# A change to a kernel

A Trainium2 kernel in raw Bass. Each change is traced through the code before it is run; then its result is given, and at the end why.

## The inputs

The reference program's inputs, by name, type and shape:

~~~text
L0_attn_x: float32 [8, 512, 128]
L0_attn_Wq: float32 [128, 128]
L0_attn_Wk: float32 [128, 128]
L0_attn_Wv: float32 [128, 128]
L0_ffn_Wqkv: float32 [6, 128, 3072]
L0_ffn_q_scale: float32 [6, 64]
L0_ffn_k_scale: float32 [6, 64]
L0_ffn_Wo: float32 [6, 1024, 128]
L0_ffn_ln_g: float32 [6, 128]
L0_ffn_ln_b: float32 [6, 128]
L0_ffn_W1: float32 [6, 128, 682]
L0_ffn_b1: float32 [6, 682]
L0_ffn_W2: float32 [6, 341, 128]
L0_ffn_b2: float32 [6, 128]
~~~

## The kernel

This version passes the check below. Parts that the changes do not touch are left out, as marked.

~~~python
from contextlib import ExitStack
import numpy as np
import concourse.bass as bass
from concourse import mybir
F32 = mybir.dt.float32
BF16 = mybir.dt.bfloat16
I32 = mybir.dt.int32
ALU = mybir.AluOpType
ACT = mybir.ActivationFunctionType
AX = mybir.AxisListType
P = 128
B, N, C = 8, 512, 128
T = N // P
EPS = 1e-5
GH, GD = 16, 8
# ... lines 16 to 23 left out
        self.sem, self.per = sem, per
    def at(self, batch, n):
        assert 1 <= n <= self.per
        return batch * self.per + self.per + n
    def before(self, batch):
        return batch * self.per + self.per
def rsqrt(eng, y, x, t, magic, steps, batch, n):
    eng.scalar_tensor_tensor(y.bitcast(I32), x.bitcast(I32), -0.5, magic, ALU.mult, ALU.add).then_inc(steps.sem, 1)
    for i in range(3):
        eng.wait_ge(steps.sem, steps.at(batch, n + 3 * i + 1))
        eng.tensor_tensor(t, y, x, ALU.mult).then_inc(steps.sem, 1)
        eng.wait_ge(steps.sem, steps.at(batch, n + 3 * i + 2))
        eng.scalar_tensor_tensor(t, t, -0.5, y, ALU.mult, ALU.mult).then_inc(steps.sem, 1)
        eng.wait_ge(steps.sem, steps.at(batch, n + 3 * i + 3))
        eng.scalar_tensor_tensor(y, t, 1.5, y, ALU.add, ALU.mult).then_inc(steps.sem, 1)
    eng.wait_ge(steps.sem, steps.at(batch, n + RSQRT_LINKS))
# ... lines 40 to 44 left out
        self.sem, self.per = sem, per
    def at(self, batch, n):
        assert 1 <= n <= self.per and batch >= 0
        return batch * self.per + n
# ... lines 49 to 51 left out
def global_attention_part(nc, x_dram, w_dram, rope_dram, ident_dram, X, sum_dram, parts_dram, maxes_dram, d):
    with ExitStack() as ctx:
        sb = lambda n, s, d=F32: ctx.enter_context(nc.sbuf_tensor(n, s, d))
        ps = lambda n, s, d=F32: ctx.enter_context(nc.psum_tensor(n, s, d))
        sem = lambda n: ctx.enter_context(nc.semaphore(n))
        tally = lambda n, per: Tally(sem("ga_" + n), per)
# ... lines 58 to 62 left out
        ident = sb("ga_ident", [P, P])
# ... lines 64 to 95 left out
        centre = sb("ga_centre", [P, P])
# ... lines 97 to 109 left out
        consts, va_set, ks_set = sem("ga_consts"), sem("ga_va_set"), sem("ga_ks_set")
# ... lines 111 to 134 left out
        where = {}
# ... lines 136 to 140 left out
        def fold_views(layer, part):
            k, f = layer % 2, s_ps[:, 0:2] if layer < EARLY else f_ps[:, where["fold", layer, part]]
# ... lines 143 to 146 left out
        def _(sp):
# ... lines 148 to 151 left out
            sp.dma_start(ident[:], ident_dram).then_inc(ident_in, 16)
            sp.dma_start(w[:], w_dram).then_inc(consts, 16)
            sp.dma_start(rope[:], rope_dram).then_inc(consts, 16)
# ... lines 155 to 157 left out
            sp.dma_start(centre[:], d["centre"]).then_inc(vec_loaded, 16)
# ... lines 159 to 171 left out
            def stack(n, i):
# ... lines 173 to 177 left out
                dst = (qs, ks)[i]
                for z in range(2):
                    for j, term in enumerate(TERMS):
                        at = 64 * z + GD * j
                        src = parts_dram[n, :, i, term[i]].rearrange("(hp z d) n -> z d hp n", z=2, d=GD)
                        sp.dma_start(dst[at:at + GD, n % 3], src[z]).then_inc(stacked[n % 3].sem, 16)
# ... lines 184 to 188 left out
            def take_maxima(n, h):
# ... lines 190 to 192 left out
                src = maxes_dram[n, h].rearrange("c (hp z t) n -> z c hp (t n)", z=2, t=T)
                for z in range(2):
                    sp.dma_start(qs[64 * z + KROWS:64 * z + AROWS, n % 3, 4 * h:4 * h + 4], src[z]).then_inc(m_rows[h].sem, 16)
# ... lines 196 to 209 left out
        def _(pe):
            pe.wait_ge(ident_in, 16)
            ring = {"used": 0, "freed": [None, None]}
            def slot(name, freed_by, value):
                k = where[name] = ring["used"] % 2
                if ring["freed"][k] is not None:
                    last, count = ring["freed"][k]
                    pe.wait_ge(last.sem, count)
                ring["freed"][k] = (freed_by, value)
                ring["used"] += 1
                return k
            def turn_tokens(b):
                pe.wait_ge(normed.sem, normed.at(b, T))
                k = slot(("x", b), x_done, x_done.at(b, 1))
                for t in range(T):
                    last = pe.transpose(f_ps[:, k, 0, t * P:(t + 1) * P], xn[:, b % 4, t], ident[:])
                last.then_inc(lt_ready.sem, 1)
            def project(n, i):
                if n is None:
                    return
                if n == 0 and i == 0:
                    pe.wait_ge(consts, 32)
# ... lines 232 to 234 left out
                if z == 0:
                    slot(("proj", n, side), prod_done, prod_done.at(n, 2 * side + 2))
                pe.matmul(f_ps[:, where["proj", n, side], z, :], w[:, i, :], X[:, n, 1:1 + N], start=True, stop=True).then_inc(proj_ready.sem, 1)
            def values(n):
                if n is None:
                    return
                if n == 0:
                    pe.wait_ge(consts, 32)
                pe.wait_ge(x_done.sem, x_done.at(n, 1))
                k = slot(("v", n), v_ready, v_ready.at(n, 1))
# ... lines 245 to 247 left out
            def first(n, i):
# ... lines 249 to 253 left out
                k = slot(("first", n, i), max_done, max_done.at(n, i + 1))
# ... lines 255 to 258 left out
            def transposed_maxima(n, h):
# ... lines 260 to 262 left out
                k = slot(("maxima", n, h), neg_done, neg_done.at(n, h + 1))
                pe.matmul(f_ps[0:MH, k, 0, 0:P], mx[:, h].rearrange("p a z t -> p (a z t)"), ident[:], start=True, stop=True).then_inc(mt_ready.sem, 1)
# ... lines 265 to 278 left out
            def meet(n, q, half):
# ... lines 280 to 291 left out
                for c in range(4):
                    last = pe.matmul(pv_ps[32 * c:32 * c + 32, lo:lo + N // 2], va[:, n % 3, kt, 4 * j + c, :], pt[:, (QUADS * n + q) % 3, c, lo:lo + N // 2],
                                     start=(kt == 0 and half == 0), stop=(kt == T - 1), skip_group_check=True)
                if half:
                    last.then_inc(pv_done.sem, 1)
            def out(n, j):
# ... lines 298 to 300 left out
                k = slot(("out", n, j), out_steps, out_steps.at(n, 2 * j + 2))
                for t in range(T):
                    last = pe.transpose(f_ps[:, k, 0, t * P:(t + 1) * P], os[:, j % 2, t * P:(t + 1) * P], ident[:])
                last.then_inc(ot_ready.sem, 1)
            def fold(n, i):
# ... lines 306 to 311 left out
                if layer >= EARLY and part < 3:
                    slot(("fold", layer, kind), late_taken, late_taken.at(layer - EARLY, kind + 1))
                elif part < 3 and i:
                    pe.wait_ge(early_taken.sem, 3 * layer + part)
                f = s_ps[:, 0:2] if layer < EARLY else f_ps[:, where["fold", layer, kind]]
# ... lines 317 to 321 left out
                elif part == 2:
# ... lines 323 to 325 left out
                    pe.matmul(f[:, 0, :], centre[:], gained[:, 0:N], start=True, stop=True)
                    pe.matmul(f[:, 1, 0:2 * P], centre[:], gained[:, N:N + 2 * P], start=True, stop=True)
                else:
                    pe.matmul(f[:, 1, 2 * P:2 * P + 2 * NC_], ident[:], pvec[:, layer, 2:2 + 2 * NC_], start=True, stop=False, skip_group_check=True)
                    for c in range(2 * NC_):
                        last = pe.matmul(f[:, 1, 2 * P + c:2 * P + c + 1], raw_1[:, k, c, :], pvec[:, layer, 1:2], start=False, stop=True, skip_group_check=True)
# ... lines 332 to 361 left out
        def _(dve):
# ... lines 363 to 369 left out
            def normalise(g):
                lo, hi = (T * x for x in GROUPS_LN[g])
                dve.wait_ge(x_in[g], 16)
                for i in range(lo, hi):
                    last = dve.bn_stats(stats[:, i, :], xt[:, i // T, i % T, :])
                last.then_inc(ln_steps.sem, 1)
                dve.wait_ge(ln_steps.sem, ln_steps.at(g, 1))
                for i in range(lo, hi):
                    last = dve.bn_aggr(mv[:, i, :], stats[:, i, :])
                last.then_inc(ln_steps.sem, 1)
                dve.wait_ge(ln_steps.sem, ln_steps.at(g, 2))
                dve.tensor_scalar(var[:, lo:hi], mv[:, lo:hi, 1], EPS, None, ALU.add).then_inc(ln_steps.sem, 1)
                dve.wait_ge(ln_steps.sem, ln_steps.at(g, 3))
                rsqrt(dve, rstd[:, lo:hi], var[:, lo:hi], tmp[:, lo:hi], magic[:].to_broadcast([P, hi - lo]), ln_steps, g, 3)
# ... lines 384 to 388 left out
            def products(n, *tiles):
                if n is None:
                    return
                for i in tiles:
                    side, z = i // 2, i % 2
                    if n == 0 and i == 0:
                        dve.wait_ge(consts, 32)
                    dve.wait_ge(proj_ready.sem, proj_ready.at(n, i + 1))
                    if n and z == 0:
                        dve.wait_ge(full_ready.sem, full_ready.at(n - 1, 6 * side + 1))
                    dve.tensor_tensor(prod[:, i, :], f_ps[:, where["proj", n, side], z, :], rope[:, z, :], ALU.mult).then_inc(prod_done.sem, 1)
            def maxima(n, *pairs):
                if n is None:
                    return
                for i in pairs:
                    k, hp, t = where["first", n, i], i // T, i % T
# ... lines 405 to 408 left out
            def negate(n, h):
                if n is None:
                    return
                k = where["maxima", n, h]
# ... lines 413 to 416 left out
            def output(n, j):
                if n is None:
                    return
                k = where["out", n, j]
# ... lines 421 to 430 left out
                dve.tensor_tensor(y[:, n % 2, :, 32 * j:32 * j + 32].rearrange("p t (c d) -> p t c d", d=GD), o[:, :, :, 0:GD],
                                  rec[:].unsqueeze(3).to_broadcast([P, T, 4, GD]), ALU.mult).then_inc(out_steps.sem, 1)
# ... lines 433 to 440 left out
            def take_late(n, i):
# ... lines 442 to 450 left out
                dst, src = fold_views(layer, part)
                dve.tensor_copy(dst, src).then_inc(late_taken.sem, 1)
# ... lines 453 to 459 left out
            def body(x_0, x_1, x_2, x_3):
                products(x_0, 0, 1); maxima(x_2, 31); maxima(x_1, 0); negate(x_2, 1); maxima(x_1, 1); products(x_0, 2, 3)
# ... lines 462 to 468 left out
        def _(act):
# ... lines 470 to 474 left out
            act.wait_ge(consts, 32)
# ... lines 476 to 478 left out
            def copy_x(b):
                act.wait_ge(lt_ready.sem, lt_ready.at(b, 1))
                act.copy(X[:, b, 1:1 + N], f_ps[:, where["x", b], 0, :]).then_inc(x_done.sem, 1)
            copy_x(0)
            def copy_values(n):
                if n is None:
                    return
                k = where["v", n]
# ... lines 487 to 501 left out
            def take_early(n, i):
# ... lines 503 to 508 left out
                dst, src = fold_views(layer, part)
                act.copy(dst, src).then_inc(early_taken.sem, 1)
# ... lines 511 to 596 left out
                cut_maxima(x_2, 1); cut_sums(x_0, 0); cut_sums(x_0, 1); cut_maxima(x_1, 0); add_tokens(x_2)
            bodies(body)
LAYERS = 6
LH, LD = 16, 64
HALF = LD // 2
INNER = LH * LD
WIN = 32
NW = N // WIN
SPAN = 2 * WIN
HID = C * 4 * 2 // 3
CHUNKS = tuple((k, min(P, HID - k)) for k in range(0, HID, P))
NC_ = len(CHUNKS)
F1 = 2 * NC_ * P + 2 * NC_
NPRE = 2 + 2 * NC_
MASKED = -1e30
TINY = 1e-24
# ... lines 613 to 619 stand in the diff
def layers_part(nc, X, d):
    with ExitStack() as ctx:
        sb = lambda n, s, dt=F32: ctx.enter_context(nc.sbuf_tensor("ly_" + n, s, dt))
        ps = lambda n, s, dt=F32: ctx.enter_context(nc.psum_tensor("ly_" + n, s, dt))
        sem = lambda n: ctx.enter_context(nc.semaphore("ly_" + n))
        tally = lambda n, per: Tally(sem(n), per)
        wqk = sb("wqk", [P, UNITS, TILES, P])
        mvo = sb("mvo", [P, LH, P])
        w1c = sb("w1c", [P, F1])
        w2 = sb("w2", [P, NC_, P])
# ... lines 630 to 640 stand in the diff
        xs = sb("xs", [P, 2, WIN + N])
        prod = sb("prod", [P, TILES, 2, N])
        sq = sb("sq", [P, TILES, N])
        nsum = sb("nsum", [P, P])
        rn = sb("rn", [P, 2, NRN])
        rnx = sb("rnx", [P, 2, T, 4, HALF])
        qr = sb("qr", [P, 2, N])
        qp = sb("qp", [P, UNITS, 2, N])
        kr = sb("kr", [P, UNITS, 2, N])
        kbd = sb("kbd", [P, 2, 2, 2, WIN + N])
        sx = sb("sx", [P, 2, T, 4, SPAN])
        smax = sb("smax", [P, 2, T, 4])
        rsum = sb("rsum", [P, 2, T, 4])
        pt = sb("pt", [P, T, LH, 2, WIN])
# ... lines 655 to 661 stand in the diff
        nq_ps = ps("nq_ps", [P, N])
        sq_sums, rt = nq_ps[:, P:P + NRN], nq_ps[:, 272:272 + NRN]
        to_ps = ps("to_ps", [P, N])
        pair_ps = ps("pair_ps", [P, 2, 2, N])
        early, consts, xs_set, kbd_set = (sem(x) for x in ("early", "consts", "xs_set", "kbd_set"))
        wqk_loaded = [tally(f"wqk_loaded_{g}", 16) for g in range(UNITS)]
        mvo_loaded = tally("mvo_loaded", 16)
        up_loaded = tally("up_loaded", 32)
        xs_ready = tally("xs_ready", 2)
        proj_ready = tally("proj_ready", 16)
        sq_done = tally("sq_done", 16)
        sq_added = tally("sq_added", 2 * UNITS)
        prod_done = tally("prod_done", 16)
        rot_done = tally("rot_done", 4 * UNITS)
        qp_loaded = tally("qp_loaded", 16 * 4 * UNITS)
        ns_ready = tally("ns_ready", UNITS)
        ns_copied = tally("ns_copied", 1)
        ss_ready = tally("ss_ready", 1)
        steps = tally("steps", STEPS)
        rnx_done = tally("rnx_done", UNITS)
        spread_ready = tally("spread_ready", UNITS)
        keys_done = tally("keys_done", UNITS)
        kbd_loaded = [tally(f"kbd_loaded_{k}", 16 * 8 * UNITS // 2) for k in range(2)]
        s_ready = tally("s_ready", UNITS)
        s_masked = tally("s_masked", UNITS)
        s_scaled = tally("s_scaled", UNITS)
        s_max = tally("s_max", UNITS)
        s_less = tally("s_less", UNITS)
        p_exp = tally("p_exp", UNITS)
        p_sum = tally("p_sum", 2 * UNITS)
        p_ready = tally("p_ready", UNITS)
        pt_done = tally("pt_done", UNITS)
        xtr_ready = tally("xtr_ready", 1)
        xt_done = tally("xt_done", 1)
        u_ready = tally("u_ready", 2 * T)
        u_copied = tally("u_copied", 2 * T)
# ... lines 698 to 706 stand in the diff
        gate_done = tally("gate_done", NC_)
        hid_done = tally("hid_done", NC_)
        ffn_ready = tally("ffn_ready", 1)
        x2_done = tally("x2_done", 1)
        sums_in = [sem(f"sums_in_{k}") for k in range(2)]
        res_ready, res_done, res_stored = sem("res_ready"), sem("res_done"), sem("res_stored")
        block = ctx.enter_context(nc.Block())
        ITEMS = LAYERS * B
        known = lambda n: n if 0 <= n < ITEMS else None
        where = {}
        LAST = ITEMS - B
        half = B // 2
        sums = lambda b: wqk[:, b].rearrange("p t c -> p (t c)") if b < half else tables[:, b - half]
        def bodies(body):
            for i in range(-1, ITEMS + 6):
                body(i, known(i + 1), *(known(i - k) for k in range(7)))
        @block.sync
        def _(sp):
            def load_wqk(layer, g):
                sp.dma_start(wqk[:, g], d["wqk"][layer][:, g]).then_inc(wqk_loaded[g].sem, 16)
            def load_mvo(layer):
                sp.dma_start(mvo[:], d["mvo"][layer]).then_inc(mvo_loaded.sem, 16)
            def load_up(layer):
                sp.dma_start(w1c[:], d["w1c"][layer]).then_inc(up_loaded.sem, 16)
                sp.dma_start(w2[:], d["w2"][layer]).then_inc(up_loaded.sem, 16)
            load_wqk(0, 0)
            sp.dma_start(tables[:], d["rot"]).then_inc(early, 16)
            sp.dma_start(few[:], d["few"]).then_inc(early, 16)
            for dst, src in ((heads, d["heads"]), (ident, d["ident"])):
# ... lines 736 to 742 stand in the diff
            sp.wait_ge(kbd_set, 1)
            def queries(n, g):
                sp.wait_ge(rot_done.sem, rot_done.at(n, 4 * g + 2))
                if n:
                    sp.wait_ge(s_ready.sem, s_ready.at(n - 1, g + 1))
                for p in range(2):
                    for half in range(2):
                        sp.dma_start(qp[64 * half:64 * half + 64, g, p], qr[64 * p:64 * p + 64, half]).then_inc(qp_loaded.sem, 16)
            def keys(n, g):
                sp.wait_ge(keys_done.sem, keys_done.at(n, g + 1))
                if UNITS * n + g >= 2:
                    sp.wait_ge(s_ready.sem, UNITS * n + g - 1)
                for p in range(2):
                    for z in range(2):
                        for half in range(2):
                            src, dst = 64 * p + 32 * z, 64 * half + 32 * z
                            sp.dma_start(kbd[dst:dst + 32, g % 2, p, z, WIN:], kr[src:src + 32, g, half]).then_inc(kbd_loaded[g % 2].sem, 16)
            def next_wqk(n, g):
                if n % B == B - 1 and n + 1 < ITEMS:
                    sp.wait_ge(proj_ready.sem, proj_ready.at(n, TILES * g + TILES))
                    load_wqk(n // B + 1, g)
            def next_mvo(n):
                if n % B == B - 1 and n + 1 < ITEMS:
                    sp.wait_ge(att_ready.sem, att_ready.at(n, 1))
                    load_mvo(n // B + 1)
            def next_up(n):
                if n % B == B - 1 and n + 1 < ITEMS:
                    sp.wait_ge(ffn_ready.sem, ffn_ready.at(n, 1))
                    load_up(n // B + 1)
            def load_sums():
                sp.wait_ge(proj_ready.sem, proj_ready.at(ITEMS - 1, 16))
                sp.dma_start(wqk[:].rearrange("p b t c -> p (b t) c"), d["sum"][0:half].rearrange("b (t p) c -> p (b t) c", p=P)).then_inc(sums_in[0], 16)
                sp.wait_ge(prod_done.sem, prod_done.at(ITEMS - 1, 16))
# ... lines 776 to 779 left out
            def body(i, x_ahead, x_0, x_1, x_2, x_3, x_4, x_5, x_6):
# ... lines 781 to 783 left out
                if x_4 is not None: next_mvo(x_4)
# ... lines 785 to 793 left out
        def _(pe):
            ring = {"used": 0, "freed": [None, None], "to": None}
            def slot(name, freed_by, value):
                k = ring["used"] % 2
                if ring["freed"][k] is not None:
                    last, count = ring["freed"][k]
                    pe.wait_ge(last.sem, count)
                ring["freed"][k] = (freed_by, value)
                ring["used"] += 1
                where[name] = k
                return k
            def take_to(freed_by, value):
                if ring["to"] is not None:
                    last, count = ring["to"]
                    pe.wait_ge(last.sem, count)
                ring["to"] = (freed_by, value)
            def project(n, *tiles):
                for j in tiles:
                    g = j // TILES
                    if j == 0:
                        pe.wait_ge(xs_ready.sem, xs_ready.at(n, 2))
                    if n % B == 0 and j % TILES == 0:
                        pe.wait_ge(wqk_loaded[g].sem, wqk_loaded[g].at(n // B, 16))
                    if 16 * n + j >= 2:
                        pe.wait_ge(prod_done.sem, 16 * n + j - 1)
                        pe.wait_ge(sq_done.sem, 16 * n + j - 1)
                    pe.matmul(pj_ps[:, j % 2, :], wqk[:, g, j % TILES, :], xs[:, n % 2, WIN:], start=True, stop=True).then_inc(proj_ready.sem, 1)
            def square_sums(n, g):
# ... lines 822 to 828 stand in the diff
                        last = pe.matmul(nq_ps[32 * t:32 * t + 32, 0:P], heads[:, g, side, :], sq[:, 2 * side, t * P:(t + 1) * P],
                                         start=(g == 0 and side == 0), stop=(g == UNITS - 1 and side == 1), skip_group_check=True)
                last.then_inc(ns_ready.sem, 1)
            def sums_by_token(n):
                pe.wait_ge(ns_copied.sem, ns_copied.at(n, 1))
# ... lines 834 to 850 stand in the diff
                k = slot(("keys", n, g), keys_done, keys_done.at(n, g + 1))
                for t in range(T):
                    last = pe.transpose(pair_ps[:, k, 0, t * P:(t + 1) * P], rnx[:, g % 2, t].rearrange("p h d -> p (h d)"), ident[:])
                last.then_inc(spread_ready.sem, 1)
            def scores(n, g):
                k = slot(("scores", n, g), s_masked, s_masked.at(n, g + 1))
                pe.wait_ge(qp_loaded.sem, qp_loaded.at(n, 16 * 4 * (g + 1)))
                pe.wait_ge(kbd_loaded[g % 2].sem, kbd_loaded[g % 2].at(n, 16 * 8 * (g // 2 + 1)))
                for t in range(T):
                    for p in range(2):
                        for c in range(4):
                            w, at = 4 * t + c, 256 * (t % 2) + 128 * p
                            last = pe.matmul(pair_ps[32 * c:32 * c + 32, k, t // 2, at:at + 128], qp[:, g, p, WIN * w:WIN * w + WIN],
                                             kbd[:, g % 2, p, :, WIN * w:WIN * w + SPAN], start=True, stop=True, skip_group_check=True)
                last.then_inc(s_ready.sem, 1)
            def token_transposes(n):
                k = slot(("xt", n), xt_done, xt_done.at(n, 1))
                for late in range(2):
                    for t in range(T):
                        at = t * P + WIN * late
                        last = pe.transpose(pair_ps[:, k, late, t * P:(t + 1) * P], xs[:, n % 2, at:at + P], ident[:])
                last.then_inc(xtr_ready.sem, 1)
            def attend(n, t):
# ... lines 874 to 876 left out
                ks = [slot(("u", n, 2 * t + j), u_copied, u_copied.at(n, 2 * t + j + 1)) for j in range(2)]
                for late in range(2):
                    for c in range(4):
                        rows = slice(32 * c, 32 * c + 32)
                        mm = pe.matmul(pair_ps[:, ks[c // 2], c % 2, :], xt[rows, late, t, :], pt[rows, t, :, late, :],
                                       start=(late == 0), stop=(late == 1), skip_group_check=True)
                        if late and c % 2:
                            mm.then_inc(u_ready.sem, 1)
            def combine(n, *hs):
                for h in hs:
                    if h == 0:
                        pe.wait_ge(u_copied.sem, u_copied.at(n, 2 * T))
                        if n % B == 0:
                            pe.wait_ge(mvo_loaded.sem, mvo_loaded.at(n // B, 16))
                        take_to(x1_done, x1_done.at(n, 1))
# ... lines 892 to 901 stand in the diff
                    if n % B == 0:
                        pe.wait_ge(up_loaded.sem, up_loaded.at(n // B, 32))
                k = slot(("up", n, c), hid_done, hid_done.at(n, c + 1))
                for side in (1, 0):
                    at = P * (NC_ * side + c)
                    pe.matmul(pair_ps[:, k, side, :], w1c[:, at:at + P], xn[:], start=True, stop=True).then_inc(h_ready.sem, 1)
            def down(n):
                for c in range(NC_):
                    pe.wait_ge(hid_done.sem, hid_done.at(n, c + 1))
                    if c == 0:
                        take_to(x2_done, x2_done.at(n, 1))
                    last = pe.matmul(to_ps[:], w2[:, c, :], hid[:, c, :], start=(c == 0), stop=(c == NC_ - 1))
                last.then_inc(ffn_ready.sem, 1)
            def turn_back(*items):
                for b in items:
                    if b == 0:
                        pe.wait_ge(prod_done.sem, prod_done.at(ITEMS - 1, 16))
                        pe.wait_ge(sq_done.sem, sq_done.at(ITEMS - 1, 16))
# ... lines 920 to 922 left out
                    for t in range(T):
                        last = pe.transpose(pj_ps[:, b % 2, t * P:(t + 1) * P], X[:, b, 1 + t * P:1 + (t + 1) * P], ident[:])
                    last.then_inc(res_ready, 1)
            def body(i, x_ahead, x_0, x_1, x_2, x_3, x_4, x_5, x_6):
                if x_1 is not None: project(x_1, 0)
                if x_4 is not None: combine(x_4, 2, 3, 4, 5)
                if x_1 is not None: project(x_1, 1)
                if x_2 is not None: spread_norms(x_2, 0); spread_norms(x_2, 1)
                if x_4 is not None: combine(x_4, 6)
                if x_1 is not None: project(x_1, 2)
                if x_4 is not None: combine(x_4, 7)
                if x_5 is not None: spread_rstd(x_5)
                if i == ITEMS + 4: turn_back(2)
                if x_4 is not None: combine(x_4, 8, 9, 10)
                if x_1 is not None: project(x_1, 3)
                if x_4 is not None: combine(x_4, 11, 12, 13, 14)
                if x_2 is not None: scores(x_2, 0)
                if x_1 is not None: square_sums(x_1, 0)
                if x_4 is not None: combine(x_4, 15)
                if x_1 is not None: project(x_1, 4)
                if x_3 is not None: attend(x_3, 0)
                if x_1 is not None: project(x_1, 5, 6)
                if x_3 is not None: attend(x_3, 1)
                if x_1 is not None: project(x_1, 7)
                if x_2 is not None: scores(x_2, 1)
                if x_5 is not None: up(x_5, 0)
                if i == ITEMS + 4: turn_back(3)
                if x_1 is not None: project(x_1, 8, 9); square_sums(x_1, 1)
                if x_3 is not None: attend(x_3, 2)
                if x_1 is not None: project(x_1, 10)
                if x_2 is not None: spread_norms(x_2, 2)
                if x_1 is not None: project(x_1, 11)
                if x_5 is not None: up(x_5, 1)
# ... lines 956 to 962 stand in the diff
                if x_5 is not None: up(x_5, 2)
                if i == ITEMS + 4: turn_back(5)
                if x_2 is not None: scores(x_2, 2); scores(x_2, 3)
                if x_1 is not None: square_sums(x_1, 3)
                if x_5 is not None: down(x_5)
# ... lines 968 to 974 stand in the diff
            turn_back(7)
        @block.vector
        def _(dve):
            dve.memset(xs[:], 0.0).then_inc(xs_set, 1)
            dve.memset(kbd[:], 0.0).then_inc(kbd_set, 1)
            dve.wait_ge(early, 32)
            def products(n, *tiles):
                for j in tiles:
                    g, k = j // TILES, j % TILES
                    dve.wait_ge(sq_done.sem, sq_done.at(n, j + 1))
                    if UNITS * n + g and k % 2 == 0:
                        dve.wait_ge(rot_done.sem, 4 * (UNITS * n + g - 1) + k + 2)
                    table = 2 * (k // 2)
                    dve.scalar_tensor_tensor(prod[:, k], pj_ps[:, j % 2, :].unsqueeze(1).to_broadcast([P, 2, N]), gains[:, n // B, k:k + 1],
                                             tables[:, table:table + 2, :], ALU.mult, ALU.mult).then_inc(prod_done.sem, 1)
            def norms(k):
                if not 0 <= k < ITEMS + LATE:
# ... lines 992 to 1005 stand in the diff
                    dve.wait_ge(h_ready.sem, h_ready.at(n - 1, 2 * NC_))
                dve.tensor_tensor(xn[:], xf[:], pair_ps[:, where["rstd", n], 0, :], ALU.mult).then_inc(xn_done.sem, 1)
            def scale_keys(n, g):
                dve.wait_ge(rot_done.sem, rot_done.at(n, 4 * g + 4))
                dve.wait_ge(spread_ready.sem, spread_ready.at(n, g + 1))
                dve.tensor_tensor(kr[:, g], kr[:, g], pair_ps[:, where["keys", n, g], 0, :].unsqueeze(1).to_broadcast([P, 2, N]),
                                  ALU.mult).then_inc(keys_done.sem, 1)
            def mask_scores(n, g):
                dve.wait_ge(s_ready.sem, s_ready.at(n, g + 1))
                if UNITS * n + g >= 2:
                    dve.wait_ge(pt_done.sem, UNITS * n + g - 1)
                dve.tensor_tensor(sx[:, g % 2], pair_ps[:, where["scores", n, g]].rearrange("p b (t h k) -> p (b t) h k", h=4, k=SPAN),
                                  mask[:].unsqueeze(2).to_broadcast([P, T, 4, SPAN]), ALU.add).then_inc(s_masked.sem, 1)
            def score_maxima(n, g):
                dve.wait_ge(s_masked.sem, s_masked.at(n, g + 1))
# ... lines 1021 to 1040 left out
            def gated(n, c):
# ... lines 1042 to 1044 left out
                dve.scalar_tensor_tensor(hid[:, c, :], pair_ps[:, where["up", n, c], 0, :], w1c[:, at:at + 1], hid[:, c, :],
# ... lines 1046 to 1054 left out
                    dve.wait_ge(sums_in[b // half], 16)
                    dve.tensor_tensor(sums(b), pj_ps[:, b % 2, :], sums(b), ALU.add).then_inc(res_done, 1)
            def body(i, x_ahead, x_0, x_1, x_2, x_3, x_4, x_5, x_6):
                if i == ITEMS + 4: add_sums(0, 1)
                if x_1 is not None: products(x_1, 3)
                if x_3 is not None: prob_blocks(x_3, 2); prob_blocks(x_3, 3)
                if x_2 is not None: mask_scores(x_2, 0); score_maxima(x_2, 0)
                if x_4 is not None: attention_sum(x_4)
                if x_1 is not None: products(x_1, 4, 5, 6, 7)
                if x_2 is not None: mask_scores(x_2, 1); score_maxima(x_2, 1)
                if x_5 is not None: gated(x_5, 0)
                if i == ITEMS + 4: add_sums(2)
                if x_2 is not None: prob_sums(x_2, 0)
                if x_1 is not None: products(x_1, 8, 9)
                if x_2 is not None: scale_keys(x_2, 2)
                if x_1 is not None: products(x_1, 10, 11)
# ... lines 1071 to 1077 stand in the diff
                if x_1 is not None: products(x_1, 14)
# ... lines 1079 to 1084 stand in the diff
                if x_2 is not None: score_maxima(x_2, 3)
                if x_1 is not None: scale_keys(x_1, 0)
                if x_0 is not None: products(x_0, 1)
                if x_2 is not None: prob_sums(x_2, 2)
                if x_4 is not None: normalise(x_4)
                if x_0 is not None: products(x_0, 2)
                if x_1 is not None: scale_keys(x_1, 1)
                if x_2 is not None: prob_sums(x_2, 3)
            bodies(body)
            add_sums(5, 6, 7)
        @block.scalar
        def _(act):
            act.wait_ge(xs_set, 1)
            def shift(dst, place):
                return (dst[0:64], X[0:64, place, 1:1 + N]), (dst[64:128], X[64:128, place, 0:N])
            def tokens(n):
# ... lines 1101 to 1105 left out
                for dst, src in shift(xs[:, n % 2, WIN:], n % B):
                    act.copy(dst, src).then_inc(xs_ready.sem, 1)
            def squares(n, *tiles):
                for j in tiles:
# ... lines 1110 to 1113 left out
                    act.activation(sq[:, k, :], pj_ps[:, j % 2, :], ACT.Square).then_inc(sq_done.sem, 1)
            def copy_sums(n):
                act.wait_ge(ns_ready.sem, ns_ready.at(n, UNITS))
                if n:
                    act.wait_ge(ss_ready.sem, ss_ready.at(n - 1, 1))
                act.copy(nsum[:], nq_ps[:, 0:P]).then_inc(ns_copied.sem, 1)
            def widen_norms(n, g):
                act.wait_ge(steps.sem, steps.at(n, STEPS))
                if UNITS * n + g >= 2:
                    act.wait_ge(spread_ready.sem, UNITS * n + g - 1)
                rk = rn[:, n % 2, 0:NSUM].rearrange("p (t r) -> p t r", t=T)[:, :, LH + 4 * g:LH + 4 * g + 4]
                act.copy(rnx[:, g % 2], rk.unsqueeze(3).to_broadcast([P, T, 4, HALF])).then_inc(rnx_done.sem, 1)
            def exponentials(n, g):
                act.wait_ge(s_scaled.sem, s_scaled.at(n, g + 1))
                act.activation(sx[:, g % 2], sx[:, g % 2], ACT.Exp).then_inc(p_exp.sem, 1)
            def copy_tokens(n):
                act.wait_ge(xtr_ready.sem, xtr_ready.at(n, 1))
                if n:
                    act.wait_ge(u_ready.sem, u_ready.at(n - 1, 2 * T))
                act.copy(xt[:].rearrange("p l t c -> p l (t c)"), pair_ps[:, where["xt", n]]).then_inc(xt_done.sem, 1)
            def take_u(n, *pairs):
                for k in pairs:
                    act.wait_ge(u_ready.sem, u_ready.at(n, k + 1))
                    if k == 0 and n:
                        act.wait_ge(att_ready.sem, att_ready.at(n - 1, 1))
                    at = 2 * (k % 2)
                    act.copy(u[:, k // 2, at:at + 2].rearrange("p c h q -> p c (h q)"), pair_ps[:, where["u", n, k]]).then_inc(u_copied.sem, 1)
            def ffn_tokens(n):
                act.wait_ge(x1_done.sem, x1_done.at(n, 1))
                if n:
# ... lines 1144 to 1154 stand in the diff
                    act.wait_ge(ffn_ready.sem, ffn_ready.at(n - 1, 1))
                at = 2 * NC_ * P + NC_ + c
                act.activation(hid[:, c, :], pair_ps[:, where["up", n, c], 1, :], ACT.Gelu, bias=w1c[:, at:at + 1]).then_inc(gate_done.sem, 1)
            def body(i, x_ahead, x_0, x_1, x_2, x_3, x_4, x_5, x_6):
                if x_2 is not None: widen_norms(x_2, 3)
                if x_3 is not None: exponentials(x_3, 3)
                if x_1 is not None: squares(x_1, 3, 4)
                if x_3 is not None: take_u(x_3, 0, 1)
                if x_1 is not None: squares(x_1, 5, 6)
                if x_3 is not None: take_u(x_3, 2)
                if x_1 is not None: squares(x_1, 7)
                if x_3 is not None: take_u(x_3, 3)
                if x_2 is not None: exponentials(x_2, 0)
                if x_5 is not None: gates(x_5, 0)
                if x_4 is not None: ffn_tokens(x_4)
                if x_1 is not None: squares(x_1, 8, 9)
                if x_3 is not None: take_u(x_3, 4, 5)
# ... lines 1172 to 1178 stand in the diff
                if x_3 is not None: take_u(x_3, 7)
                if x_1 is not None: squares(x_1, 15)
                if x_5 is not None: gates(x_5, 2)
                if x_2 is not None: exponentials(x_2, 1)
                if x_1 is not None: copy_sums(x_1)
                if x_0 is not None: tokens(x_0); squares(x_0, 0)
                if x_1 is not None: widen_norms(x_1, 0)
                if x_2 is not None: copy_tokens(x_2)
                if x_1 is not None: widen_norms(x_1, 1)
                if x_0 is not None: squares(x_0, 1)
                if x_2 is not None: exponentials(x_2, 2)
                if x_1 is not None: widen_norms(x_1, 2)
                if x_0 is not None: squares(x_0, 2)
            bodies(body)
        @block.gpsimd
        def _(pool):
            def rotate(n, g, side):
                pool.wait_ge(prod_done.sem, prod_done.at(n, TILES * g + 2 * side + 2))
                if side:
                    dst = kr[:, g]
                    if n:
                        pool.wait_ge(kbd_loaded[g % 2].sem, kbd_loaded[g % 2].at(n - 1, 16 * 8 * (g // 2 + 1)))
                else:
                    dst = qr[:]
# ... lines 1203 to 1205 left out
                pool.tensor_tensor(dst[:, 0], low[:, 0], high[:, 1], ALU.subtract).then_inc(rot_done.sem, 1)
                pool.tensor_tensor(dst[:, 1], low[:, 1], high[:, 0], ALU.add).then_inc(rot_done.sem, 1)
# ... lines 1208 to 1211 left out
            def less_max(n, g):
                pool.wait_ge(s_max.sem, s_max.at(n, g + 1))
                pool.tensor_tensor(sx[:, g % 2], sx[:, g % 2], smax[:, g % 2].unsqueeze(3).to_broadcast([P, T, 4, SPAN]),
                                   ALU.subtract).then_inc(s_less.sem, 1)
            def scale_scores(n, g):
                rq = rn[:, n % 2, 0:NSUM].rearrange("p (t r) -> p t r", t=T)[:, :, 4 * g:4 * g + 4]
                pool.wait_ge(steps.sem, steps.at(n, STEPS))
                pool.wait_ge(s_less.sem, s_less.at(n, g + 1))
                pool.tensor_tensor(sx[:, g % 2], sx[:, g % 2], rq.unsqueeze(3).to_broadcast([P, T, 4, SPAN]),
                                   ALU.mult).then_inc(s_scaled.sem, 1)
            def normal_probs(n, g):
                pool.wait_ge(p_sum.sem, p_sum.at(n, 2 * g + 2))
                pool.tensor_tensor(sx[:, g % 2], sx[:, g % 2], rsum[:, g % 2].unsqueeze(3).to_broadcast([P, T, 4, SPAN]),
                                   ALU.mult).then_inc(p_ready.sem, 1)
            def body(i, x_ahead, x_0, x_1, x_2, x_3, x_4, x_5, x_6):
# ... lines 1227 to 1244 left out
def program(nc, a):
    with nc.sbuf_tensor("x_all", [P, B, 1 + N], F32) as X:
        global_attention_part(nc, a["x"], a["ga_w"], a["ga_rope"], a["ident"], X, a["sum"], a["ga_parts"], a["ga_maxes"], a)
        layers_part(nc, X, a)
def rope_tables():
# ... lines 1250 to 1253 left out
    sign = np.where(np.arange(P) % 2 == 0, -1, 1).astype(f)
# ... lines 1255 to 1261 left out
    q_sin, q_cos, k_sin, k_cos = f(8.0) * np.sin(ang) * scale, f(8.0) * np.cos(ang) * scale, np.sin(ang) / scale, np.cos(ang) / scale
    four = [q_cos, q_sin, k_cos, k_sin]
    return np.ascontiguousarray(np.stack([np.tile(a.T, (4, 1)) for a in four], axis=1).astype(f))
def score_mask():
    q = np.arange(P) % WIN
    k = np.arange(SPAN)
    seen = (q[:, None] <= k) & (k <= q[:, None] + WIN)
    first = (np.arange(P)[:, None] >= WIN) | (k[None] >= WIN)
    m = np.zeros((P, T, SPAN), np.float32)
    m[:] = np.where(seen, 0, MASKED)[:, None]
    m[:, 0] = np.where(seen & first, 0, MASKED)
    return m
def constants():
    p = np.arange(P)
    heads = np.zeros((P, UNITS, 2, 2 * LH), np.float32)
    for g in range(UNITS):
# ... lines 1278 to 1284 stand in the diff
        "heads": heads,
        "eps": eps,
        "mask": score_mask(),
        "ga_rope": rope_tables(),
        "rot": rotation_tables(),
    }
def laid_out(i):
    a = {k: np.asarray(v) for k, v in i.items()}
    swap = np.arange(P) ^ 1
    wq, wk, wv = a["L0_attn_Wq"].T, a["L0_attn_Wk"].T, a["L0_attn_Wv"].T
    qkv = a["L0_ffn_Wqkv"].reshape(LAYERS, C, 3, LH, LD)
    qk = qkv[:, :, :2].reshape(LAYERS, C, 2, UNITS, 4, 2, HALF).transpose(0, 1, 3, 2, 5, 4, 6)
    pair = lambda m: m.reshape(LAYERS, LH // 2, P, C).transpose(0, 2, 1, 3)
    w1 = np.zeros((LAYERS, P, 2, NC_, P), np.float32)
    w2 = np.zeros((LAYERS, NC_, P, C), np.float32)
# ... lines 1300 to 1308 left out
    return {
# ... lines 1310 to 1317 left out
        "few": np.concatenate([gains.transpose(1, 0, 2).reshape(P, LAYERS * TILES), a["L0_ffn_b2"].T, np.full((P, 1), 1.0 / C, np.float32),
                               np.full((P, 1), MAGIC_BITS, np.float32)], axis=1),
    }
def kernel(**inputs):
# ... lines 1322 to 1326 left out
    arrays["mask"] = arrays["mask"].astype(ml_dtypes.bfloat16)
# ... lines 1328 to 1336 left out
~~~

## The check

Each version is built for the chip and then run in the instruction-level simulator with its race detector on. The run must end, and the outputs must be finite and agree with the reference within bounds. A version can fail by a data race, a semaphore race, a deadlock, NaN or inf, wrong values, a read of memory that it has not written, or a refusal by the build. The simulator fills memory that was never written with NaN and refuses most reads of bytes that still belong to an earlier tile.

## Change 1, to the kernel above

~~~diff
--- before.py
+++ after.py
@@ -613,7 +613,7 @@
 UNITS = 4
 TILES = 4
 NSUM = T * 2 * LH
-NRN = NSUM + T
+NRN = NSUM + 2 * T
 STEPS = 1 + RSQRT_LINKS
 LATE = 3
 NFEW = LAYERS * (TILES + 1) + 2
@@ -630,11 +630,9 @@
         few = sb("few", [P, NFEW])
         gains = few[:, 0:LAYERS * TILES].rearrange("p (l j) -> p l j", j=TILES)
         b2 = few[:, LAYERS * TILES:LAYERS * (TILES + 1)]
-        mean = few[:, NFEW - 2:NFEW - 1]
         magic = few[:, NFEW - 1:NFEW].bitcast(I32)
         tables = sb("tables", [P, 4, N])
         ident = sb("ident", [P, P])
-        centre = sb("centre", [P, P])
         heads = sb("heads", [P, UNITS, 2, 32])
         mask = sb("mask", [P, T, SPAN], BF16)
         eps = sb("eps", [P, NRN])
@@ -655,7 +653,7 @@
         xt = sb("xt", [P, 2, T, P])
         u = sb("u", [P, T, 4, LH, WIN])
         xf = sb("xf", [P, N])
-        csq = sb("csq", [P, N])
+        halves = sb("halves", [P, T, 6])
         xn = sb("xn", [P, N])
         hid = sb("hid", [P, NC_, N])
         pj_ps = ps("pj_ps", [P, 2, N])
@@ -698,9 +696,9 @@
         att_ready = tally("att_ready", 1)
         x1_done = tally("x1_done", 1)
         xf_done = tally("xf_done", 2)
-        xc_ready = tally("xc_ready", 1)
-        csq_done = tally("csq_done", 1)
-        var_ready = tally("var_ready", 1)
+        xt_turned = tally("xt_turned", 1)
+        halves_done = tally("halves_done", 1)
+        var_done = tally("var_done", 1)
         rb_ready = tally("rb_ready", 1)
         xn_done = tally("xn_done", 1)
         h_ready = tally("h_ready", 2 * NC_)
@@ -736,7 +734,7 @@
                 sp.dma_start(dst[:], src).then_inc(consts, 16)
             for g in range(1, UNITS):
                 load_wqk(0, g)
-            for dst, src in ((mask, d["mask"]), (eps, d["eps"]), (centre, d["centre"])):
+            for dst, src in ((mask, d["mask"]), (eps, d["eps"])):
                 sp.dma_start(dst[:], src).then_inc(consts, 16)
             load_mvo(0)
             load_up(0)
@@ -822,7 +820,7 @@
                 if g == 0 and n:
                     pe.wait_ge(steps.sem, steps.at(n - 1, STEPS))
                 elif g == 0:
-                    pe.wait_ge(consts, 16 * 5)
+                    pe.wait_ge(consts, 16 * 4)
                 for side in range(2):
                     pe.wait_ge(sq_added.sem, sq_added.at(n, 2 * g + side + 1))
                     for t in range(T):
@@ -834,17 +832,11 @@
                 if n:
                     pe.wait_ge(steps.sem, steps.at(n - 1, STEPS))
                 pe.transpose(sq_sums[:, 0:P], nsum[:], ident[:]).then_inc(ss_ready.sem, 1)
-            def variance(n):
-                pe.wait_ge(csq_done.sem, csq_done.at(n, 1))
-                pe.wait_ge(steps.sem, steps.at(n + LATE - 1, STEPS))
-                for t in range(T):
-                    last = pe.matmul(sq_sums[:, P + t:P + t + 1], csq[:, t * P:(t + 1) * P], mean, start=True, stop=True, skip_group_check=True)
-                last.then_inc(var_ready.sem, 1)
             def spread_rstd(n):
                 pe.wait_ge(steps.sem, steps.at(n + LATE, STEPS))
                 k = slot(("rstd", n), xn_done, xn_done.at(n, 1))
                 for t in range(T):
-                    last = pe.transpose(pair_ps[:, k, 0, t * P:(t + 1) * P], rn[:, (n + LATE) % 2, NSUM + t:NSUM + t + 1].to_broadcast([P, P]), ident[:])
+                    last = pe.transpose(pair_ps[:, k, 0, t * P:(t + 1) * P], rn[:, (n + LATE) % 2, NSUM + 2 * t + 1:NSUM + 2 * t + 2].to_broadcast([P, P]), ident[:])
                 last.then_inc(rb_ready.sem, 1)
             def spread_norms(n, g):
                 pe.wait_ge(rnx_done.sem, rnx_done.at(n, g + 1))
@@ -892,10 +884,12 @@
                     last = pe.matmul(to_ps[:], mvo[:, h, :], u[:, :, :, h, :].rearrange("p t c q -> p (t c) q"), start=(h == 0), stop=(h == LH - 1))
                     if h == LH - 1:
                         last.then_inc(att_ready.sem, 1)
-            def centred(n):
+            def turn_ffn_tokens(n):
                 pe.wait_ge(xf_done.sem, xf_done.at(n, 2))
-                k = slot(("xc", n), csq_done, csq_done.at(n, 1))
-                pe.matmul(pair_ps[:, k, 0, :], centre[:], xf[:], start=True, stop=True).then_inc(xc_ready.sem, 1)
+                k = slot(("turned", n), halves_done, halves_done.at(n, 1))
+                for t in range(T):
+                    last = pe.transpose(pair_ps[:, k, 0, t * P:(t + 1) * P], xf[:, t * P:(t + 1) * P], ident[:])
+                last.then_inc(xt_turned.sem, 1)
             def up(n, c):
                 if c == 0:
                     pe.wait_ge(xn_done.sem, xn_done.at(n, 1))
@@ -956,7 +950,7 @@
                 if i == ITEMS + 4: turn_back(4)
                 if x_2 is not None: spread_norms(x_2, 3)
                 if x_1 is not None: square_sums(x_1, 2); project(x_1, 12)
-                if x_4 is not None: centred(x_4)
+                if x_4 is not None: turn_ffn_tokens(x_4)
                 if x_1 is not None: project(x_1, 13)
                 if x_3 is not None: attend(x_3, 3)
                 if x_1 is not None: project(x_1, 14, 15)
@@ -968,7 +962,6 @@
                 if i == ITEMS + 4: turn_back(6)
                 if x_2 is not None: token_transposes(x_2)
                 if x_1 is not None: sums_by_token(x_1)
-                if x_4 is not None: variance(x_4)
                 if x_3 is not None: combine(x_3, 0, 1)
                 if i == ITEMS + 3: turn_back(0, 1)
             bodies(body)
@@ -992,14 +985,28 @@
                     return
                 lo, hi = (0 if k < ITEMS else NSUM), (NRN if k >= LATE else NSUM)
                 if k == 0:
-                    dve.wait_ge(consts, 16 * 5)
+                    dve.wait_ge(consts, 16 * 4)
                 if k < ITEMS:
                     dve.wait_ge(ss_ready.sem, ss_ready.at(k, 1))
                 if k >= LATE:
-                    dve.wait_ge(var_ready.sem, var_ready.at(k - LATE, 1))
+                    dve.wait_ge(var_done.sem, var_done.at(k - LATE, 1))
                 dve.scalar_tensor_tensor(sq_sums[:, lo:hi], sq_sums[:, lo:hi], TINY, eps[:, lo:hi], ALU.max, ALU.add).then_inc(steps.sem, 1)
                 dve.wait_ge(steps.sem, steps.at(k, 1))
                 rsqrt(dve, rn[:, k % 2, lo:hi], sq_sums[:, lo:hi], rt[:, lo:hi], magic.to_broadcast([P, hi - lo]), steps, k, 1)
+            def token_halves(n):
+                dve.wait_ge(xt_turned.sem, xt_turned.at(n, 1))
+                if n:
+                    dve.wait_ge(var_done.sem, var_done.at(n - 1, 1))
+                k = where["turned", n]
+                for t in range(T):
+                    last = dve.bn_stats(halves[:, t, :], pair_ps[:, k, 0, t * P:(t + 1) * P])
+                last.then_inc(halves_done.sem, 1)
+            def variances(n):
+                dve.wait_ge(halves_done.sem, halves_done.at(n, 1))
+                dve.wait_ge(steps.sem, steps.at(n + LATE - 1, STEPS))
+                for t in range(T):
+                    last = dve.bn_aggr(sq_sums[:, NSUM + 2 * t:NSUM + 2 * t + 2], halves[:, t, :])
+                last.then_inc(var_done.sem, 1)
             def normalise(n):
                 dve.wait_ge(rb_ready.sem, rb_ready.at(n, 1))
                 if n:
@@ -1071,7 +1078,9 @@
                 if x_5 is not None: gated(x_5, 1)
                 if i == ITEMS + 4: add_sums(3)
                 if x_2 is not None: scale_keys(x_2, 3)
-                if x_1 is not None: products(x_1, 12, 13)
+                if x_1 is not None: products(x_1, 12)
+                if x_4 is not None: token_halves(x_4)
+                if x_1 is not None: products(x_1, 13)
                 if x_2 is not None: prob_blocks(x_2, 0)
                 if x_5 is not None: gated(x_5, 2)
                 if i == ITEMS + 4: add_sums(4)
@@ -1079,6 +1088,7 @@
                 if x_2 is not None: mask_scores(x_2, 2); score_maxima(x_2, 2); prob_sums(x_2, 1)
                 if x_5 is not None: ffn_sum(x_5)
                 if x_1 is not None: products(x_1, 15)
+                if x_4 is not None: variances(x_4)
                 norms(i - 1)
                 if x_2 is not None: prob_blocks(x_2, 1); mask_scores(x_2, 3)
                 if x_0 is not None: products(x_0, 0)
@@ -1144,11 +1154,6 @@
                     act.wait_ge(xn_done.sem, xn_done.at(n - 1, 1))
                 for dst, src in shift(xf[:], n % B):
                     act.copy(dst, src).then_inc(xf_done.sem, 1)
-            def centred_squares(n):
-                act.wait_ge(xc_ready.sem, xc_ready.at(n, 1))
-                if n:
-                    act.wait_ge(var_ready.sem, var_ready.at(n - 1, 1))
-                act.activation(csq[:], pair_ps[:, where["xc", n], 0, :], ACT.Square).then_inc(csq_done.sem, 1)
             def gates(n, c):
                 act.wait_ge(h_ready.sem, h_ready.at(n, 2 * c + 1))
                 if c == 0 and n:
@@ -1172,7 +1177,6 @@
                 if x_1 is not None: squares(x_1, 10, 11)
                 if x_5 is not None: gates(x_5, 1)
                 if x_1 is not None: squares(x_1, 12)
-                if x_4 is not None: centred_squares(x_4)
                 if x_1 is not None: squares(x_1, 13)
                 if x_3 is not None: take_u(x_3, 6)
                 if x_1 is not None: squares(x_1, 14)
@@ -1278,7 +1282,7 @@
         for side in range(2):
             heads[p, g, side, LH * side + 4 * g + p // HALF] = 1
     eps = np.zeros((P, NRN), np.float32)
-    eps[:, NSUM:] = EPS
+    eps[:, NSUM + 1::2] = EPS
     return {
         "ident": np.eye(P, dtype=np.float32),
         "centre": (np.eye(P) - 1.0 / C).astype(np.float32),
~~~

### Trace

1. Hunks in order.
- NRN goes from 132 to 136 (NSUM = 4*2*16 = 128), which widens `eps`, `rn`, `sq_sums` and `rt`.
- `mean` and the layers' `centre` go.
- `csq` [P,512] becomes `halves` [P,4,6].
- Tallies `xc_ready`, `csq_done`, `var_ready` become `xt_turned`, `halves_done`, `var_done`.
- One load on `consts` goes, and two waits change from 80 to 64.
- PE `variance` goes; `spread_rstd` reads column NSUM+2t+1.
- `centred` becomes `turn_ffn_tokens` (four transposes, slot "turned").
- DVE gains `token_halves` and `variances`; `norms` waits on `var_done`.
- ACT loses `centred_squares`.
- Host `eps` holds EPS on odd columns only.

2. Does the wider layout overlap inside `nq_ps`? `sq_sums` is columns 128..263, and `rt` is 272..407 of 512. They are disjoint, and all lie in one 2 KiB bank. SBUF shrinks overall: 512 B for `centre` and 2048 B for `csq` go, while `halves` adds 96 B and the widening tens of bytes.

3. `consts` count: heads, ident, mask and eps give 4*16 = 64, matching both waits. `few` keeps its layout, so `magic` at NFEW-1 still holds. The first part loads its own `ga_centre` from `d["centre"]`, and the host still supplies that array.

4. Are the values right? `xf` is feature by token. Each transpose puts 128 tokens on partitions and 128 features along the free dim, so `bn_stats` reduces over features. `normalise(g)` in the first part takes `mv[:, lo:hi, 1]` as variance, so odd columns are the variance, and EPS and the column in `spread_rstd` agree. A negative mean becomes max(mean, 1e-24)+0; its rsqrt is about 1e12, finite, and nothing reads it. `xn` was already `xf` times rstd, so the centring of the product does not move.

5. Legality: VectorE reads one PSUM operand in `bn_stats`. `bn_aggr` writes fp32 into PSUM, a 4-byte dtype, which the engine may write.

6. Slot "turned": it takes the ring position of "xc", so parity is unchanged. PE issues it after project 12; DVE frees it after products 12. `attend(x_3, 3)` takes two slots and may wait for `halves_done`; DVE reaches `token_halves` using only project 12 and its squares, which PE has already issued. No cycle appears. `where["turned", n]` is filled when the PE block is traced, before the DVE block.

7. Tally ends: n=0 runs at i=4 and waits for `steps.at(2, STEPS)`, from `norms(2)` at i=3. The last, n=ITEMS-1=47, runs at i=51 and waits for steps of 49, from `norms(49)` at i=50. `norms(50)` then waits for `var_done.at(47, 1)`. All are reached. `halves` is reread and rewritten with waits on `halves_done` and `var_done`. The rewrite of `xf` waits for `xn_done` of the item before, which follows through rb_ready, steps and `var_done` from the transposes.

8. Which waits left with `variance`? It ran on PE, after `sums_by_token(x_1)`, so its writes into `nq_ps` followed the ACT read in `copy_sums` through `ns_copied`, and `norms` followed through `var_ready`. Only one engine was in that bank at a time. Even `square_sums`, writing columns 0..127 which `norms` never touches, waits for `steps.at(n - 1, STEPS)`.

9. What now orders `variances` against the other users of that bank? Its waits are `halves_done.at(n, 1)` and `steps.at(n + LATE - 1, STEPS)`, namely its own engine and the preceding norms. At i=4: x_4=0, x_1=3, x_5=None. After `norms(2)`, PE is free to run `square_sums(3, 0..3)`, ACT runs `copy_sums(3)`, and PE runs `sums_by_token(3)`, writing columns 128..255. DVE writes 256..263 of the same bank in `variances(0)`. None of the three waits for `var_done`, and `variances` waits for neither `ns_ready`, `ns_copied` nor `ss_ready`.

10. Does an earlier DVE instruction bring an order? `products(3, 15)` implies project 15 only. `mask_scores(2, 2)` implies `scores(2, 2)`, which PE issues before `square_sums(3, 3)`. With x_5 None there is no `ffn_sum`. So `square_sums(3, 3)` by PE and `bn_aggr` by DVE are unordered on bank and partitions.

11. In a middle trip, i=20, `ffn_sum(15)` comes before `variances(16)`. Its body is left out; if it waits for `ffn_ready`, then PE has finished `down(15)` and, matmuls completing in order, `square_sums(19, 3)`. That closes the PE accumulation, but not the rest: `copy_sums(19)` waits for `ns_ready` and `ss_ready` of 18, and `sums_by_token(19)` waits for `ns_copied` and `steps.at(18, STEPS)`. Both can be active while the four `bn_aggr` write.

12. Does disjoint columns rescue it? The Trainium skill's page on PSUM says that any pairing of two different engines in the same bank and 32-partition quadrant raises PSUM_COLLISION, even at disjoint columns, and that an ACT or DVE write may be dropped. Here all 128 partitions are touched. The passing code keeps ACT and DVE apart likewise on `pj_ps`: `products` waits for `sq_done` although both only read.

13. The reverse side is closed: `norms(i - 1)` follows `variances` and waits for `ss_ready`, and the next `square_sums` waits for its steps. The window is thus from `norms(i-2)` to `norms(i-1)`, exactly where `variances` sits.

14. Weighing: arithmetic, counts, slots and space hold. The one fault is the move of the variance write from PE to DVE without an order against PE writes and the ACT read of `nq_ps`, first possible in body 4. The forecast is an unordered access to one PSUM bank; the residual doubt is whether timing or the detector's granularity lets disjoint columns through.

Verdict before the run: it fails with a data race (chance of passing: 20 in 100).

### Result

The version failed with a data race.

~~~text
PsumBankConflict: PSUM bank conflict (core 0): DVE WRITE(ly_nq_ps) and the earlier PE WRITE(ly_nq_ps) both use PSUM bank 2, partitions 0-31, and nothing orders them: the earlier instruction is PE instruction #3174 and engine DVE is only synchronized with PE instructions through #3125.
Prior Instruction I-10723 :  PE Matmult wait:S[ly_steps]>=33 out=[dt.float32@ly_nq_ps_set+128:[[512, 128], [1, 128]]] in=[dt.float32@ly_ident_set:[[128, 128], [1, 128]], dt.float32@ly_nsum_set:[[128, 128], [1, 128]]] start_tensor_calc=True stop_tensor_calc=True is_transpose=True tile_size=(128, 128) tile_position=(0, 0)  update:S[ly_ss_ready]++1
Current Instruction I-27252 : DVE BNStatsAggregate wait:S[ly_steps]>=33 out=[dt.float32@ly_nq_ps_set+256:[[512, 128], [1, 2]]] in=[dt.float32@ly_halves_set:[[24, 128], [1, 6]]] 
~~~

## Trying a fix

Step 9 found it. PE #3174, I-10723, is the transpose of `sums_by_token(3)`; I-27252 is `bn_aggr` of `variances(0)`. Both wait only for `ly_steps` at 33, which is `steps.at(2, STEPS)`; DVE knows PE only through #3125. An order behind `ss_ready` is missing.

~~~diff
--- before.py
+++ after.py
@@ -1005,4 +1005,6 @@
                 dve.wait_ge(halves_done.sem, halves_done.at(n, 1))
                 dve.wait_ge(steps.sem, steps.at(n + LATE - 1, STEPS))
+                if n + LATE < ITEMS:
+                    dve.wait_ge(ss_ready.sem, ss_ready.at(n + LATE, 1))
                 for t in range(T):
                     last = dve.bn_aggr(sq_sums[:, NSUM + 2 * t:NSUM + 2 * t + 2], halves[:, t, :])
~~~

`ss_ready.at(n + LATE, 1)` follows `square_sums`, `copy_sums` and the transpose; the next `square_sums` waits for the steps after `variances`. The last three items have no such PE work. The directly following `norms(i - 1)` already waits for the same count, so no new cycle arises. No count or space changes. The remaining risk is a second fault hidden so far, for instance in the values or in left-out lines. Chance of passing: 88 in 100.

The patched version passed the check.

The run confirms the forecast; on a chip the patched version was not run. It cures the fault: `variances` now follows the transpose, the ACT read and the square sums. "Both wait only for `ly_steps` at 33" is false of the code: the transpose also waits for `ns_copied`, and `variances` for `halves_done`. What is given up is only the overlap of the four `bn_aggr` with that work, which was the fault. The wait in `norms` could move ahead of `variances` instead, if the trips without `variances` keep it; that was not run.

## Why change 1 failed

The rule is in the message and on the Trainium skill's PSUM page: two engines in one bank and quadrant need an order, disjoint columns included. In the first kernel the variance write was a PE matmul issued after `sums_by_token`, so PE's own order protected it. On a chip an overlap in time would raise PSUM_COLLISION and could drop the DVE write; not run.

The trace in hindsight. The forecast of the trace was right. Steps 8 to 10 decided it: the variance write left PE's order, and `variances` waited for neither `ns_ready`, `ns_copied` nor `ss_ready`.

Step 6 is false in "using only project 12 and its squares": before `token_halves`, DVE also runs `gated(x_5, 1)` and `scale_keys(x_2, 3)`. The latter needs `spread_norms(x_2, 3)`, which PE issues before the turned slot, so no cycle follows from it. `products(x_1, 12)` itself also waits for `rot_done` of the unit before.

Step 11 rested on the left-out body of `ffn_sum`, and said so. The result settles the doubt of step 14: the detector works by bank and partitions, and disjoint columns do not excuse the pair. The ACT read of `copy_sums`, a second pair the trace named, is ordered in the patched version by the same wait.

To carry over. When a write into a shared PSUM bank moves to another engine, list every other engine's access to that bank in the same 32-partition quadrants between the two waits around it, whatever columns they use. Each must be ordered before or after the write in place of the old engine's program order; one wait may order several, as `ss_ready` does here.
